# A change to a kernel

A Trainium2 kernel in Tile. Each change is traced through the code before it is run; then its result is given, and at the end why.

## The inputs

From the reference program:

~~~python
kernel_name = 'mk_adj_preln_d4_adj_128_f2ca2a'
~~~

The reference program's inputs, by name, type and shape:

~~~text
x: float32 [64, 256, 128]
adj: float32 [64, 256, 256]
L0_gnn_W: float32 [128, 128]
L0_gnn_b: float32 [128]
L1_gnn_att_w: float32 [256]
L1_gnn_att_b: float32 []
L2_gnn_W1: float32 [256, 128]
L2_gnn_b1: float32 [128]
L2_gnn_g1: float32 [128]
L2_gnn_be1: float32 [128]
L2_gnn_W2: float32 [256, 128]
L2_gnn_b2: float32 [128]
L2_gnn_g2: float32 [128]
L2_gnn_be2: float32 [128]
L3_gnn_ws0: float32 [128, 128]
L3_gnn_bs0: float32 [128]
L3_gnn_wd0: float32 [128, 128]
L3_gnn_bd0: float32 [128]
L3_gnn_wn0: float32 [128, 128]
L3_gnn_bn0: float32 [128]
L3_gnn_wu0: float32 [384, 128]
L3_gnn_bu0: float32 [128]
L3_gnn_ws1: float32 [128, 128]
L3_gnn_bs1: float32 [128]
L3_gnn_wd1: float32 [128, 128]
L3_gnn_bd1: float32 [128]
L3_gnn_wn1: float32 [128, 128]
L3_gnn_bn1: float32 [128]
L3_gnn_wu1: float32 [384, 128]
L3_gnn_bu1: float32 [128]
L3_gnn_ws2: float32 [256, 128]
L3_gnn_bs2: float32 [128]
L3_gnn_wd2: float32 [256, 128]
L3_gnn_bd2: float32 [128]
L3_gnn_wn2: float32 [256, 128]
L3_gnn_bn2: float32 [128]
L3_gnn_wu2: float32 [384, 128]
L3_gnn_bu2: float32 [128]
L3_gnn_ws3: float32 [384, 128]
L3_gnn_bs3: float32 [128]
L3_gnn_wd3: float32 [384, 128]
L3_gnn_bd3: float32 [128]
L3_gnn_wn3: float32 [384, 128]
L3_gnn_bn3: float32 [128]
L3_gnn_wu3: float32 [384, 128]
L3_gnn_bu3: float32 [128]
~~~

## The kernel

This version passes the check below. Parts that the changes do not touch are left out, as marked.

~~~python
from contextlib import ExitStack
import concourse.bass as bass
import concourse.tile as tile
from concourse import mybir
from concourse._compat import with_exitstack
from concourse.masks import make_identity
F32 = mybir.dt.float32
AF = mybir.ActivationFunctionType
ALU = mybir.AluOpType
AX = mybir.AxisListType
BF16 = mybir.dt.bfloat16
FP16 = mybir.dt.float16
P = 128
N = 256
NC = N // P
D = 128
GI = 8
GS = 4
IB, NIB = 32, 8
JB, NJB = 86, 3
NQ = P // IB
ROWS = P - IB
NT = NIB * NJB
NF = NC * NJB
CAP = 128
TB = 4
TE = 6
GAPL, GAPM, GAPE, SETL = 0.4, 0.2, 0.15, 1.0
MSGS = 4
LN_EPS = 1e-5
DEG_EPS = 1e-6
MIN_NORM = 1e-15
U_MAX = 1.0 - 2.0**-23
L2_EPS = 1e-12
SIG_MIN, SIG_MAX = -87.0, 43.0
TINY = 1e-12
def in_turn(main, side):
    got, live = [None, None], [main, side]
    while any(live):
        for n in (0, 0, 1):
            if live[n] is not None:
                try:
                    next(live[n])
                except StopIteration as e:
                    got[n], live[n] = e.value, None
    return got
class Graph:
    pass
class Clock:
    WINDOW, FED = 3.4133, 0.36
    AFTER = {"vector": 0.034, "scalar": 0.034, "gpsimd": 0.07, "tensor": 0.055, "sync": 0.06}
    SETS = {AF.Exp: "natural_log_exp_and_others", AF.Ln: "natural_log_exp_and_others"}
    SETS |= {AF.Gelu: "gelu_and_others", AF.Tanh: "gelu_and_others"}
    def __init__(self, tc):
        self.tc, self.nc = tc, tc.nc
        self.free, self.written, self.read = {}, {}, {}
        self.now = self.end = 0.0
        self.set = self.first = self.kind = self.issue = None
        self.data, self.shares, self.held = 0.0, False, [0.0, 0.0]
        self.window, self.fed, self.full = self.WINDOW, 0.0, True
    def __getattr__(self, name):
        return Engine(self, name, getattr(self.nc, name))
    def since(self, time):
        self.end = self.now = max(self.end, time)
    def cost(self, engine, name, begin, out, args, kw):
        def columns(x):
            n = 1
            for k in x.shape[1:]:
                n *= k
            return n
        n = columns(out)
        if engine == "vector":
            if name in ("tensor_reduce", "bn_stats"):
                n = columns(kw.get("in_", args[1] if len(args) > 1 else None))
            each = {"reciprocal": 0.0055, "tensor_tensor_scan": 0.002}.get(name, 0.00105)
            ends = 0.15 + 0.06 * sum(hasattr(x, "ap") and x.free_size() == 1 for x in args[2:])
            if name == "tensor_tensor" and args[1].dtype == FP16 or self.shares and name.startswith("tensor_scalar"):
                each /= 2
            elif name == "tensor_tensor_reduce":
                ends += 0.04
            ends += n * each
            return ends - 0.082, ends
        if engine == "scalar":
            func = kw.get("func", args[2] if len(args) > 2 else None)
            ends = 0.16 + n * 0.00085 + (0.04 if func else 0)
            ends += sum(0.09 for k in ("bias", "scale") if hasattr(kw.get(k), "shape"))
# ... lines 87 to 121 left out
        return max(0.4, moved), 1.7 + moved
    def could(self, time, engine, functions, shares):
        other = functions and functions != self.set
        if shares:
            time = max(time, self.held[engine == "vector"])
        return max(time, self.free.get(engine, 0.0)) + (SETL if other else 0.0)
    fill = None
    def keep_warm(self, begin):
        lhsT, rhs, out = self.fill
        gap = begin - self.free.get("tensor", 0.0)
        n = int((gap - GAPM) / GAPE) if gap > GAPL and begin > 100 else 0
        if any(end > self.free.get("tensor", 0.0) for end, _ in self.read.get(out.name, {}).values()):
            n = 0
        for _ in range(n):
            self.tc.keep_in_program_order(
                self.nc.tensor.matmul(out, lhsT=lhsT, rhs=rhs, start=False, stop=False, skip_group_check=True)
            )
            self.fed += rhs.shape[1]
    @staticmethod
    def box(x):
        (step, n), *free = x.ap
        p, f = divmod(x.offset, step) if step else (0, x.offset)
        return x.name, (p, p + n, f, f + 1 + sum(abs(k) * (m - 1) for k, m in free))
    @staticmethod
    def shared(engine, name, ins):
        wide = [x for x in ins if x.ap[1:] and (len(x.ap) > 2 or x.ap[1][1] > 1)]
        if engine == "gpsimd":
            return bool(wide) and name in ("tensor_tensor", "tensor_copy") and max(x.free_size() for x in wide) >= P
        if engine != "vector" or any(x.name.startswith(("bank", "pagg")) for x in ins):
            return False
        if name.startswith("tensor_scalar") or name == "tensor_copy":
            return True
        two = ("tensor_tensor", "scalar_tensor_tensor", "tensor_tensor_reduce")
        return name in two and len({x.dtype for x in ins}) == 1
    @staticmethod
    def meet(a, b):
        return a[0] < b[1] and b[0] < a[1] and a[2] < b[3] and b[2] < a[3]
    def took(self, engine, name, args, kw):
        tiles = [(k, x) for k, x in (*enumerate(args), *kw.items()) if hasattr(x, "shape") and hasattr(x, "name")]
        out = kw.get("out", args[0] if args else None)
        ins = [self.box(x) for k, x in tiles if k not in (0, "out", "accum_out")]
        outs = [self.box(x) for k, x in tiles if k in (0, "out", "accum_out")]
        begin = self.now
        after = self.AFTER[engine]
        for at, of in ((self.written, ins), (self.written, outs), (self.read, outs)):
            for name_, box in of:
                for other, (end, by) in at.get(name_, {}).items():
                    if (by != engine or of is ins and engine != "tensor") and self.meet(box, other):
                        begin = max(begin, end + after)
        self.data = max(self.data, begin)
        begin = max(begin, self.free.get(engine, 0.0))
        self.shares = self.shared(engine, name, [x for k, x in tiles if k not in (0, "out", "accum_out")])
        if self.shares:
            begin = max(begin, self.held[engine == "vector"])
        self.issue = begin
        if engine == "tensor" and self.fill:
            self.keep_warm(begin)
        busy, ends = self.cost(engine, name, begin, out, args, kw)
        self.free[engine] = begin + busy
        if self.shares:
            self.held[engine == "gpsimd"] = begin + ends
        for at, of in ((self.read, ins), (self.written, outs)):
            for name_, box in of:
                at.setdefault(name_, {})[box] = begin + ends, engine
        return begin + ends
class Engine:
    def __init__(self, clock, name, engine):
        self.clock, self.name, self.engine = clock, name, engine
    def __getattr__(self, op):
        f = getattr(self.engine, op)
        def issue(*args, **kw):
            c = self.clock
            func = kw.get("func", args[2] if self.name == "scalar" and len(args) > 2 else None)
            fresh, c.fresh = not c.first, (self.name, c.SETS.get(func))
            c.end = max(c.end, c.took(self.name, op, args, kw))
            if fresh:
                c.first = *c.fresh, c.shares
            return c.tc.keep_in_program_order(f(*args, **kw))
        return issue
class Sparse:
    def __init__(self, ctx, tc, w, most):
        self.tc, self.nc, self.w, self.most = tc, tc.nc, w, most
        self.const = ctx.enter_context(tc.tile_pool(name="const", bufs=1))
        self.nc = self.clock = Clock(tc)
        self.sb = ctx.enter_context(tc.tile_pool(name="sb", bufs=2))
        psum = bass.MemoryType.PSUM
        self.free = {"ps": 7, "psa": 1}
        for name, bufs in self.free.items():
            setattr(self, name, ctx.enter_context(tc.tile_pool(name=name, bufs=bufs, space=psum)))
        self.free |= {"msg": MSGS, "pre": 3}
        self.closed = {name: [0.0] * n for name, n in self.free.items()}
    def t(self, name, shape, bufs=None, dtype=F32):
        return self.sb.tile(shape, dtype, tag=name, name=name, bufs=bufs)
    def bank(self, pool, shape=(P, NC, N)):
        yield from self.take(pool.name)
        return pool.tile(list(shape), F32, tag="bank", name="bank")
    def take(self, name):
        while not self.closed[name]:
            yield
        time = self.closed[name].pop(0)
        if time > self.clock.end:
            self.clock.since(time)
            yield
    def close(self, pool):
        self.give(pool.name)
    def give(self, name):
        self.closed[name].append(self.clock.end)
    def c(self, name, shape, dtype=F32):
        return self.const.tile(shape, dtype, tag=name, name=name)
    def column(self, name, src, out=None):
        if out is None:
            out = self.c(name, [P, 1])
        self.nc.sync.dma_start(out=out, in_=src.rearrange("(p o) -> p o", o=1))
        return out
    def row(self, name, src, out=None):
        if out is None:
            out = self.c(name, [P, src.shape[0]])
        self.nc.sync.dma_start(out=out, in_=src.rearrange("(o f) -> o f", o=1).broadcast_to([P, src.shape[0]]))
        return out
    def matrix(self, name, src, pool=None):
        k = src.shape[0] // P
        out = (pool or self.const).tile([P, k, src.shape[1]], F32, tag=name, name=name)
        self.nc.sync.dma_start(out=out, in_=src.rearrange("(k p) n -> p k n", p=P))
        return out
    def full(self, name, shape, value):
        out = self.c(name, shape)
        self.nc.vector.memset(out, value)
        return out
    def mm(self, out, pairs):
        for n, (lhsT, rhs) in enumerate(pairs):
            self.nc.tensor.matmul(out, lhsT=lhsT, rhs=rhs, start=n == 0, stop=n == len(pairs) - 1)
    def pow(self, out, base, exponent):
        self.nc.gpsimd.tensor_tensor(out, base, exponent, ALU.pow)
    def rsqrt(self, out, base, least, op=ALU.add):
        self.nc.gpsimd.tensor_scalar(out, base, least, None, op)
        self.pow(out, out, self.mhalf[:, : out.shape[1]])
    def dot(self, out, a, b):
        junk = self.t("junk", [P, D], bufs=1)
        self.nc.vector.tensor_tensor_reduce(
            out=junk, in0=a, in1=b, scale=1.0, scalar=0.0, op0=ALU.mult, op1=ALU.add, accum_out=out
        )
    @staticmethod
    def over(row, n):
        return row.rearrange("p (o d) -> p o d", o=1).to_broadcast([P, n, row.shape[1]])
    @staticmethod
    def along(col, n):
        return col.rearrange("p (k o) -> p k o", o=1).to_broadcast([P, col.shape[1], n])
    @staticmethod
    def width(j):
        return min(JB, N - j * JB)
    def ready(self, n, part):
        return self.left[part] >= n and all(self.left[other] > n - k for other, k in self.behind[part])
    def at(self, n, part):
        times = [self.when.get((other, n - k), 0.0) for other, k in [(part, 1)] + self.behind[part]]
        return max(times)
    def leave(self, n, part):
        self.left[part] = n + 1
        self.when[part, n] = self.clock.end
    def together(self, n, pieces):
        ends = []
        def piece(one):
            yield from one
            ends.append(self.clock.end)
        self.live += [[self.clock.end, n, "", piece(one), None, self.clock.end] for one in pieces]
        while len(ends) < len(pieces):
            yield
        self.clock.since(max(ends))
    def enter(self, n, old, new):
        while not self.ready(n, new):
            yield
        self.leave(n, old)
        self.clock.since(self.at(n, new))
        yield
    def setup(self):
        nc, w = self.nc, self.w
        self.ident = self.c("ident", [P, P])
        make_identity(self.tc.nc, self.ident)
        self.ones = self.full("ones", [P, P], 1.0)
        self.half = self.full("half", [P, 2 * NC], 0.5)
        self.mhalf = self.full("mhalf", [P, NT], -0.5)
        self.setup_lanes()
        self.w0 = self.matrix("w0", w["L0_gnn_W"])
        self.b0 = self.row("b0", w["L0_gnn_b"])
        self.attw = self.c("attw", [P, 2])
        self.column(None, w["L1_gnn_att_w"][D : 2 * D], self.attw[:, 0:1])
        self.column(None, w["L1_gnn_att_w"][0:D], self.attw[:, 1:2])
        self.attb = self.row("attb", w["L1_gnn_att_b"])
        self.w1 = self.matrix("w1", w["L2_gnn_W1"])
# ... lines 310 to 327 left out
        self.pagg = self.psa.tile([P, 2, NC, D], F32, tag="pagg", name="pagg")
        nc.vector.memset(self.pagg, 0.0)
        self.clock.fill = self.identb, self.off[:, 0], self.pagg[:, 1].rearrange("p c d -> p (c d)")
    def products(self):
        nc = self.nc
        w1, b1, g1 = self.w1, self.b1, self.g1
        turned = self.table[:, 2, 6:, :]
        pt = self.ps.tile([P, 2, D], F32, tag="bank", name="bank")
# ... lines 336 to 339 left out
        pb = self.ps.tile([P, 4], F32, tag="bank", name="bank")
# ... lines 341 to 351 left out
        pq = self.ps.tile([P, D], F32, tag="bank", name="bank")
# ... lines 353 to 360 left out
        nc.vector.tensor_tensor(self.w1g, w1, self.over(g1, 2), ALU.mult)
    def fold(self):
        nc, w = self.nc, self.w
        self.wsd, self.bsd, self.wn, self.bu = [], [], [], []
        room = self.table.rearrange("p j i d -> p (j i d)")
        turn = 0
        def matrix(at, src):
            k = src.shape[0] // P
            out = room[:, at : at + src.shape[0]].rearrange("p (k n) -> p k n", k=k)
            nc.sync.dma_start(out=out, in_=src.rearrange("(k p) n -> p k n", p=P))
            return out
        for n in range(4):
# ... lines 373 to 384 left out
            for m, (s, part) in enumerate((("s", 0), ("d", 2), ("n", 1))):
# ... lines 386 to 420 left out
                yield
            self.wsd.append(wsd)
            self.bsd.append(bsd)
            self.wn.append(wn)
            self.bu.append(bu)
        nc.gpsimd.memset(self.table, 0.0)
        yield
        self.folded = True
        yield
    def setup_lanes(self):
# ... lines 431 to 435 left out
        for c in range(NC):
            cols = slice(c * P, (c + 1) * P)
            nc.vector.tensor_tensor(off[:, c, cols], off[:, c, cols], identb, ALU.subtract)
        self.off = off
        self.anew = self.c("anew", [P, NF * JB], BF16)
        nc.vector.memset(self.anew, 1.0)
        nc.vector.memset(self.anew[:, 0::JB], 0.0)
        lane1 = self.c("lane1", [P, CAP])
        incl = lane1
        nc.gpsimd.affine_select(
            out=incl, in_=self.ones, pattern=[[1, P]], compare_op=ALU.is_ge, fill=0.0, base=0, channel_multiplier=-1
        )
        for q in range(1, NQ):
            cols = slice(q * IB, (q + 1) * IB)
            nc.gpsimd.affine_select(
                out=incl[:, cols],
                in_=incl[:, cols],
                pattern=[[0, IB]],
                compare_op=ALU.is_ge,
                fill=0.0,
                base=-q * IB,
                channel_multiplier=1,
            )
        self.incl = self.c("inclb", [P, P], BF16)
        nc.vector.tensor_copy(self.incl, incl)
        self.excl = self.c("exclb", [P, P], BF16)
        nc.vector.tensor_tensor(self.excl, incl, self.ident, ALU.subtract)
        iota = dict(allow_small_or_imprecise_dtypes=True)
        self.lane = self.c("lane", [P, CAP], FP16)
        nc.gpsimd.iota(self.lane, [[1, CAP]], base=0, channel_multiplier=0, **iota)
        nc.gpsimd.iota(lane1, [[1, CAP]], base=1, channel_multiplier=0, **iota)
        nc.vector.memset(lane1[P - IB :], 1.0)
        self.lane1 = self.over(lane1, NJB)
        self.pos = []
        for n in range(2):
            pos = self.c(f"pos{n}", [P, NF, P], BF16)
            nc.vector.memset(pos, 0.0)
            for f in range(NF):
                for q in range(NQ):
                    rows = slice(q * IB, (q + 1) * IB)
                    nc.vector.tensor_copy(pos[rows, f, P - IB :], identb[rows, rows])
            self.pos.append(pos)
        self.entries = self.c("entries", [P, NJB, NIB, 2 * IB + 1])
        nc.gpsimd.memset(self.entries, 0.0)
        self.tiny = self.full("tiny", [P, 1], TINY)
        self.table = self.c("table", [P, NJB, NIB, D])
        self.near = self.c("near", [ROWS, NJB, D])
        nc.gpsimd.memset(self.near, 0.0)
        be1 = self.w["L2_gnn_be1"].rearrange("(o n d) -> o n d", o=1, n=1).broadcast_to([1, NJB, D])
        nc.sync.dma_start(out=self.near[JB : JB + 1], in_=be1)
        self.folded = False
        self.gathered = [0] * NJB
    def norm_scale(self, x, name):
        nc = self.nc
# ... lines 490 to 502 left out
    def pre_norm(self, x, name, extra=0, bufs=(1, 1)):
# ... lines 504 to 520 left out
        hT = self.t("hT" + name, [P, N], bufs=bufs[1])
        nc.scalar.copy(hT, pt)
        yield
        self.close(self.ps)
# ... lines 525 to 549 left out
        for a, of in enumerate((adj, g.adjT)):
# ... lines 551 to 557 left out
    def scaled(self, n, g):
# ... lines 559 to 565 left out
        binv = self.t("binv", [P, 2, N], bufs=1)
        nc.scalar.copy(binv, pb)
        yield
        self.close(self.ps)
        yield
        for k, of in enumerate((g.adjT, g.adj)):
            nc.gpsimd.tensor_tensor(of, of, self.over(binv[:, k, :], NC), ALU.mult)
            yield
    def lanes(self, n, g):
# ... lines 575 to 579 left out
        yield
        rank = self.t("rank", [P, NF, JB], dtype=BF16)
        nc.vector.tensor_tensor_scan(
            rank.rearrange("p f j -> p (f j)"), self.anew, mask.rearrange("p c j -> p (c j)"), 0.0, ALU.mult, ALU.add
        )
        yield
        po = yield from self.bank(self.ps, (P, 2, NF))
        self.mm(po[:, 0, :], [(self.excl, rank[:, :, JB - 1])])
        self.mm(po[:, 1, :], [(self.incl, rank[:, :, JB - 1])])
        yield
        at = self.t("at", [P, 2, NF])
        nc.vector.tensor_copy(at, po)
        yield
        lim = self.t("lim", [P, 2, NF])
        nc.vector.tensor_scalar_add(lim[:, 0, :], po[:, 0, :], -0.25)
        yield
        nc.vector.tensor_scalar_add(lim[:, 1, :], po[:, 1, :], -0.75)
        yield
        self.close(self.ps)
        nc.vector.tensor_tensor(self.most, self.most, at[:, 1, :], ALU.max)
        yield
        yield from self.enter(n, "lanes", "places")
        pos = self.pos[n % 2]
        maskb = mask.rearrange("p c (b j) -> p (c b) j", j=JB)
        for f in range(NF):
            nc.vector.scalar_tensor_tensor(
                pos[:, f, :JB], rank[:, f, :], at[:, 0, f : f + 1], maskb[:, f, :], ALU.add, ALU.mult
            )
            yield
            if f % 2:
                yield
        held = self.t("held", [P, NF, CAP], bufs=1, dtype=FP16)
        own = self.t("own", [P, NF, CAP], dtype=BF16)
        for f in range(NF):
            nc.vector.tensor_scalar(
                held[:, f, :], self.lane, lim[:, 0, f : f + 1], lim[:, 1, f : f + 1], ALU.max, ALU.min
            )
            yield
            if f % 2:
                yield
        nc.vector.tensor_tensor(own, held, self.over(self.lane, NF), ALU.is_equal)
        yield
        yield from self.enter(n, "places", "hot")
        g.hot = self.t("hot", [P, NT, CAP], bufs=3)
        g.tgt = self.t("tgt", [P, NT, IB + 1], bufs=3, dtype=BF16)
        nc.gpsimd.memset(g.tgt[:, :, IB:], 1.0)
        yield
        def block_row(i):
            c, q = divmod(i, NQ)
            rows = slice(q * IB, (q + 1) * IB)
            pr = yield from self.bank(self.ps, (P, NJB, CAP))
            for j in range(NJB):
                f = c * NJB + j
                self.mm(pr[:, j, :], [(pos[rows, f, :], own[rows, f, :])])
            yield
            nc.vector.tensor_tensor(g.hot[:, i * NJB : (i + 1) * NJB, :], pr, self.lane1, ALU.is_equal)
            yield
            self.close(self.ps)
            yield
        def targets(q):
            rows = slice(q * IB, (q + 1) * IB)
            pr = yield from self.bank(self.ps, (P, NC, NJB, IB))
            for c in range(NC):
                for j in range(NJB):
                    f = c * NJB + j
                    self.mm(pr[:, c, j, :], [(own[rows, f, :], pos[rows, f, P - IB :])])
            yield
            nc.scalar.copy(g.tgt.rearrange("p (c q j) t -> p c q j t", c=NC, q=NQ)[:, :, q, :, :IB], pr)
            yield
            self.close(self.ps)
            yield
        yield from self.together(n, [block_row(i) for i in range(NIB)] + [targets(q) for q in range(NQ)])
    def layer0(self, n, g):
        nc = self.nc
        x = g.x
        _, hT = yield from self.pre_norm(x, "0")
        psup = yield from self.bank(self.ps, (P, NC, D))
        for c in range(NC):
            self.mm(psup[:, c, :], [(hT[:, c * P : (c + 1) * P], self.w0[:, 0, :])])
        yield
        sup = self.t("h0", [P, NC, D], bufs=1)
        nc.vector.tensor_tensor(sup, psup, self.along(g.nrm, D), ALU.mult)
        yield
        self.close(self.ps)
        yield
        pout = yield from self.bank(self.ps, (P, NC, D))
        for c in range(NC):
            self.mm(pout[:, c, :], [(g.adjT[:, k, c * P : (c + 1) * P], sup[:, k, :]) for k in range(NC)])
        yield
        y = self.t("hT0", [P, N], bufs=1).rearrange("p (c d) -> p c d", c=NC)
        for c in range(NC):
            nc.vector.scalar_tensor_tensor(y[:, c, :], pout[:, c, :], g.nrm[:, c : c + 1], self.b0, ALU.mult, ALU.add)
            yield
        self.close(self.ps)
        neg = self.t("h0", [P, NC, D], bufs=1)
        nc.vector.tensor_scalar_min(neg, y, 0.0)
        yield
        nc.scalar.activation(neg, neg, AF.Exp)
        yield
        g.x1 = self.t("x1", [P, NC, D], bufs=3)
        nc.vector.scalar_tensor_tensor(g.x1, y, 0.0, x, ALU.max, ALU.add)
        yield
        nc.vector.scalar_tensor_tensor(g.x1, neg, -1.0, g.x1, ALU.add, ALU.add)
        yield
# ... lines 684 to 745 left out
        pr = yield from self.bank(self.ps)
# ... lines 747 to 750 left out
        rows = self.t("rows", [P, 2, N])
# ... lines 752 to 761 left out
        def gate():
            for c in range(NC):
                nc.vector.tensor_scalar(z[:, c, :], ni, neg[:, c, 0:1], SIG_MAX, ALU.add, ALU.min)
                yield
            nc.scalar.activation(z, z, AF.Exp)
            yield
            nc.scalar.activation(z, z, AF.Ln, bias=1.0)
            yield
# ... lines 770 to 905 left out
    def messages(self, pre, m, rs):
        nc = self.nc
        nc.vector.tensor_tensor(m, pre, self.along(rs, D), ALU.mult)
        yield
        self.close(self.ps)
        self.give("pre")
        yield
        nc.scalar.activation(m, m, AF.Gelu)
        yield
    def squares(self, out, of):
        junk = self.t("junka", [P, N], bufs=1)[:, :D]
        self.nc.scalar.activation(junk[: of.shape[0]], of, AF.Square, accum_out=out)
    def layer2(self, n, g):
        nc = self.nc
        x = g.x2
        _, hT = yield from self.pre_norm(x, "2", bufs=(1, 2))
        own = self.t("mown", [P, NC, D])
# ... lines 923 to 927 left out
        def turned():
            pt = yield from self.bank(self.ps, (P, N))
            self.mm(pt, [(self.q, hT)])
            yield
            nc.scalar.activation(t2, pt, AF.Identity, bias=self.qb)
            yield
            self.close(self.ps)
            yield
        def near_squares():
            pa = yield from self.bank(self.ps, (P, NJB, D))
            for j in range(NJB):
                w = self.width(j)
                self.mm(pa[:w, j, :], [(hT[:, j * JB : j * JB + w], self.w1[:, 0, :])])
            yield
            for j in range(NJB):
                w = self.width(j)
                self.squares(a2[:w, j : j + 1], pa[:w, j, :])
                yield
            self.close(self.ps)
            yield
        def far_squares():
            pc = yield from self.bank(self.ps, (P, NC, D + 1))
            for c in range(NC):
                self.mm(pc[:, c, :], [(hT[:, c * P : (c + 1) * P], self.w1c)])
            yield
            for c in range(NC):
                self.squares(c2[:, c : c + 1], pc[:, c, :D])
                yield
            nc.vector.scalar_tensor_tensor(c2, pc[:, :, D], self.b1sq, c2, ALU.add, ALU.add)
            yield
            self.close(self.ps)
            yield
        def diagonal():
            po = yield from self.bank(self.ps, (P, NC, D))
            for c in range(NC):
                self.mm(po[:, c, :], [(hT[:, c * P : (c + 1) * P], self.w1own)])
            yield
            nc.vector.tensor_tensor(own, po, self.over(self.b1, NC), ALU.add)
            yield
            self.close(self.ps)
            yield
            for c in range(NC):
                self.squares(var[:, NT + c : NT + c + 1], own[:, c, :])
                yield
        def sources():
            pa = yield from self.bank(self.ps, (P, NJB, D))
            for j in range(NJB):
                w = self.width(j)
                self.mm(pa[:w, j, :], [(hT[:, j * JB : j * JB + w], self.w1g[:, 0, :])])
            yield
            a = self.near
            w = self.width(NJB - 1)
            b1 = self.over(self.b1g, NJB)
            nc.vector.tensor_tensor(a[:JB, : NJB - 1], pa[:JB, : NJB - 1], b1[:JB, : NJB - 1], ALU.add)
            yield
            nc.vector.tensor_tensor(a[:w, NJB - 1], pa[:w, NJB - 1], self.b1g[:w], ALU.add)
            yield
            self.close(self.ps)
            for j in range(NJB):
                while self.gathered[j] < NC * n or not self.folded:
                    yield
                near = a[:, j].rearrange("p (o d) -> p o d", o=1).to_broadcast([ROWS, NIB, D])
                nc.sync.dma_start(out=table[:ROWS, j], in_=near)
                yield
        def targets():
            pc = yield from self.bank(self.ps, (P, NC, D))
            for c in range(NC):
                self.mm(pc[:, c, :], [(hT[:, c * P : (c + 1) * P], self.w1g[:, 1, :])])
            yield
            far = self.t("far", [P, NC * D], bufs=1)
            nc.scalar.copy(far, pc.rearrange("p c d -> p (c d)"))
            yield
            self.close(self.ps)
            while min(self.gathered) < NC * n or not self.folded:
                yield
            for q in range(NQ):
                of = self.over(far, NJB)[q * IB : (q + 1) * IB]
                rows = table[ROWS:, :, q * NC : (q + 1) * NC].rearrange("p j c d -> p j (c d)")
                nc.sync.dma_start(out=rows, in_=of)
                yield
        yield from self.together(n, [turned(), near_squares(), far_squares()])
        yield from self.enter(n, "layer2", "pairs")
        def adjacent(js):
# ... lines 1011 to 1016 left out
            for k, j in enumerate(js):
                w = self.width(j)
                nc.scalar.copy(entries[:w, j, :, :IB], pt[:w, k, :].rearrange("p (i t) -> p i t", t=IB))
                yield
            self.close(self.ps)
# ... lines 1022 to 1039 left out
        def far():
            for q in range(NQ):
                of = c2[q * IB : (q + 1) * IB].rearrange("p (o c) -> p o c", o=1).to_broadcast([IB, NJB, NC])
                nc.scalar.copy(entries[P - IB :, :, q::NQ, 2 * IB], of)
                yield
        yield from self.together(n, [f(js) for f in (adjacent, sums) for js in ((0, 1), (2,))] + [far()])
        g.wgt = self.t("wgt", [P, NT, IB], bufs=2)
        def entries_of(t0):
            pq = yield from self.bank(self.ps, (P, TE, 2 * IB + 1))
            for t in range(t0, t0 + TE):
                i, j = divmod(t, NJB)
                self.mm(pq[:, t - t0, :], [(g.hot[:, t, :], entries[:, j, i, :])])
            yield
            tgt = g.tgt[:, t0 : t0 + TE, :]
            nc.vector.tensor_tensor(g.wgt[:, t0 : t0 + TE, :], pq[:, :, :IB], tgt[:, :, :IB], ALU.mult)
            yield
            own2 = self.t("own2", [P, TE, IB + 1])
            nc.vector.tensor_tensor(own2, pq[:, :, IB:], tgt, ALU.mult)
            yield
            self.close(self.ps)
            nc.vector.tensor_reduce(var[:, t0 : t0 + TE], own2, AX.X, ALU.add)
            yield
        yield from self.together(n, [entries_of(t0) for t0 in range(0, NT, TE)] + [sources(), targets(), diagonal()])
        rs = self.t("rs2", [P, NT + NC])
        nc.vector.tensor_scalar(rs, var, 0.0, D * LN_EPS, ALU.max, ALU.add)
        yield
        nc.scalar.activation(rs, rs, AF.Ln)
        yield
        std = self.t("std", [P, NT])
        nc.scalar.activation(std, rs[:, :NT], AF.Exp, scale=0.5)
        yield
        nc.scalar.activation(rs, rs, AF.Exp, scale=-0.5)
        yield
        pt = yield from self.bank(self.ps, (P, P))
        nc.tensor.transpose(pt[:NT], std, self.ident)
        yield
        stdT = self.t("stdT", [NT, P])
        nc.scalar.copy(stdT, pt[:NT])
        yield
        self.close(self.ps)
        nc.sync.dma_start(out=g.hot[JB : JB + 1], in_=stdT)
        yield
        yield from self.enter(n, "pairs", "messages")
        g.sums = 0
        pagg = self.pagg[:, 0]
        def own_messages():
            for c in range(NC):
                nc.vector.scalar_tensor_tensor(
                    own[:, c, :], own[:, c, :], rs[:, NT + c : NT + c + 1], self.g1, ALU.mult, ALU.mult
                )
                yield
            nc.vector.tensor_tensor(own, own, self.over(self.be1, NC), ALU.add)
            yield
            nc.scalar.activation(own, own, AF.Gelu)
            yield
        def block_sums(c, j):
            ts = [(c * NQ + q) * NJB + j for q in range(NQ)]
            yield from self.take("pre")
            pre = yield from self.bank(self.ps, (P, TB, CAP))
            for q, t in enumerate(ts):
                self.mm(pre[:, q, :], [(g.hot[:, t, :], table[:, j, q * NC + c, :])])
            self.gathered[j] += 1
            yield
            yield from self.take("msg")
# ... lines 1104 to 1116 left out
            yield
        yield from self.together(n, [block_sums(c, j) for j in range(NJB) for c in range(NC)] + [own_messages()])
        while not self.ready(n, "update"):
            yield
        agg = self.t("agg", [P, NC, D], bufs=1)
        for c in range(NC):
            nc.vector.scalar_tensor_tensor(
                agg[:, c, :], own[:, c, :], g.diag[:, c : c + 1], pagg[:, c, :], ALU.mult, ALU.add
            )
            yield
# ... lines 1127 to 1131 left out
        aggT = self.t("aggT", [P, N], bufs=1)
        nc.scalar.copy(aggT, pt)
        yield
        self.close(self.ps)
        yield
        pu = yield from self.bank(self.ps, (P, NC, D))
        for c in range(NC):
            cols = slice(c * P, (c + 1) * P)
            self.mm(pu[:, c, :], [(hT[:, cols], self.w2[:, 0, :]), (aggT[:, cols], self.w2[:, 1, :])])
        yield
        y = self.t("agg", [P, NC, D], bufs=1)
        nc.vector.tensor_tensor(y, pu, self.over(self.b2, NC), ALU.add)
        yield
        self.close(self.ps)
# ... lines 1146 to 1154 left out
    def layer3(self, n, g):
        nc = self.nc
        x = g.x3
        _, hT = yield from self.pre_norm(x, "3", bufs=(1, 2))
        f = [hT]
        for k in range(4):
# ... lines 1161 to 1185 left out
            else:
# ... lines 1187 to 1194 left out
                xo = self.t("xo", [P, NC, D], bufs=1)
                nc.vector.tensor_tensor(xo, po, self.over(self.bu[k], NC), ALU.add)
                yield
                self.close(self.ps)
# ... lines 1199 to 1202 left out
        yield
        nc.sync.dma_start(out=g.out.rearrange("(c p) d -> p c d", p=P), in_=xo)
        yield
    def load(self, n, g, x, adj, out):
        nc = self.nc
        g.x, g.adj, g.out = self.t("x", [P, NC, D]), self.t("adj", [P, NC, N], bufs=7), out[n]
        nc.sync.dma_start(out=g.adj, in_=adj[n].rearrange("(c p) n -> p c n", p=P))
        nc.sync.dma_start(out=g.x, in_=x[n].rearrange("(c p) d -> p c d", p=P))
        yield
    def run(self, x, adj, out, B):
        def point(one):
            at = []
            while hasattr(one, "gi_frame") and one.gi_frame:
                at.append((one.gi_code.co_name, one.gi_frame.f_lineno))
                one = one.gi_yieldfrom
            return tuple(at)
        first = {}
        layers = {
            "load": (lambda n, g: self.load(n, g, x, adj, out), "load"),
            "adjacency": (self.adjacency, "adjacency"),
            "scaled": (self.scaled, "scaled"),
            "layer0": (self.layer0, "layer0"),
            "lanes": (self.lanes, "hot"),
            "layer1": (self.layer1, "map"),
            "layer2": (self.layer2, "update"),
            "layer3": (self.layer3, "end"),
        }
        self.behind = {
            "load": [("end", 7), ("layer0", 2)],
            "adjacency": [("load", 0), ("layer0", 2), ("end", 6)],
            "scaled": [("pairs", 0)],
            "layer0": [("adjacency", 0), ("map", 3)],
            "lanes": [("load", 0), ("places", 2)],
            "places": [("hot", 2)],
            "hot": [("messages", 3), ("pairs", 3)],
            "layer1": [("layer0", 0), ("ball", 2), ("map", 3)],
            "ball": [("map", 2)],
            "map": [("update", 3)],
            "layer2": [("map", 0), ("update", 2)],
            "pairs": [("hot", 0), ("messages", 2)],
            "messages": [],
            "update": [("end", 2)],
            "layer3": [("update", 0), ("scaled", 0)],
            "end": [],
        }
        graphs = [Graph() for _ in range(B)]
        clock = self.clock
        loaded = self.load(0, graphs[0], x, adj, out)
        next(loaded)
        self.setup()
        self.left = dict.fromkeys(self.behind, 0)
        self.when = {}
        begun = dict.fromkeys(layers, 0)
        lead = {}
        live = self.live = [[clock.end, -1, "", self.fold(), None, clock.end]]
        live.append([clock.end, 0, "load", loaded, "load", clock.end])
        begun["load"] = 1
        while self.left["end"] < B:
            for name, (layer, last) in layers.items():
                n = begun[name]
                if n < B and self.ready(n, name):
                    live.append([self.at(n, name), n, name, layer(n, graphs[n]), last, self.at(n, name)])
                    begun[name] += 1
            points = [point(one[3]) for one in live]
            begin = [clock.could(one[0] + lead.get(p, 0.0), *first.get(p, (None, None, False))) for one, p in zip(live, points)]
            soon = min(begin) + 0.05
            k = min((k for k in range(len(live)) if begin[k] <= soon), key=lambda k: (live[k][1], begin[k]))
            one = live[k]
            clock.now, clock.end = min(one[0], one[5]), one[0]
            clock.data = 0.0
            clock.first = clock.issue = None
            over = next(one[3], live) is live
            if clock.first:
                first[points[k]] = clock.first
                lead[points[k]] = clock.data - one[0]
                one[5] = clock.issue
            else:
                one[5] = clock.end
            one[0] = max(clock.end, one[0] + 0.02)
            if over:
                clock.end = one[0]
                live.remove(one)
                if one[4]:
                    self.leave(one[1], one[4])
class Dense:
    def __init__(self, ctx, tc, w):
        self.tc, self.nc, self.w = tc, tc.nc, w
        self.const = ctx.enter_context(tc.tile_pool(name="const", bufs=1))
        self.sb = ctx.enter_context(tc.tile_pool(name="sb", bufs=2))
        self.pair = ctx.enter_context(tc.tile_pool(name="pair", bufs=1))
        self.big = ctx.enter_context(tc.tile_pool(name="big", bufs=2))
        self.ps = ctx.enter_context(tc.tile_pool(name="ps", bufs=4, space=bass.MemoryType.PSUM))
        self.psr = ctx.enter_context(tc.tile_pool(name="psr", bufs=2, space=bass.MemoryType.PSUM))
        self.setup()
    def t(self, name, shape, pool=None, bufs=None):
        return (pool or self.sb).tile(shape, F32, tag=name, name=name, bufs=bufs)
    def kept(self, name, shape):
        return self.t(name, shape, bufs=1)
    def bank(self):
        return self.ps.tile([P, NC, N], F32, tag="bank", name="bank")
    def c(self, name, shape):
        return self.const.tile(shape, F32, tag=name, name=name)
    def column(self, name, src):
        out = self.c(name, [P, 1])
        self.nc.sync.dma_start(out=out, in_=src.rearrange("(p o) -> p o", o=1))
        return out
    def row(self, name, src, out=None):
        if out is None:
            out = self.c(name, [P, src.shape[0]])
        self.nc.sync.dma_start(out=out, in_=src.rearrange("(o f) -> o f", o=1).broadcast_to([P, src.shape[0]]))
        return out
    def matrix(self, name, src):
        k = src.shape[0] // P
        out = self.c(name, [P, k, src.shape[1]])
        self.nc.sync.dma_start(out=out, in_=src.rearrange("(k p) n -> p k n", p=P))
        return out
    def full(self, name, shape, value):
        out = self.c(name, shape)
        self.nc.vector.memset(out, value)
        return out
    def setup(self):
# ... lines 1324 to 1331 left out
        self.attw = self.c("attw", [P, 2])
        nc.sync.dma_start(out=self.attw[:, 0:1], in_=w["L1_gnn_att_w"][0:D].rearrange("(p o) -> p o", o=1))
        nc.sync.dma_start(out=self.attw[:, 1:2], in_=w["L1_gnn_att_w"][D : 2 * D].rearrange("(p o) -> p o", o=1))
        self.attb = self.row("attb", w["L1_gnn_att_b"])
        self.w1 = self.matrix("w1", w["L2_gnn_W1"])
# ... lines 1337 to 1369 left out
    def mm(self, out, pairs):
        for n, (lhsT, rhs) in enumerate(pairs):
            self.nc.tensor.matmul(out, lhsT=lhsT, rhs=rhs, start=n == 0, stop=n == len(pairs) - 1)
    def pow(self, out, base, exponent):
        self.nc.gpsimd.tensor_tensor(out, base, exponent, ALU.pow)
    def rsqrt(self, out, x, tmp):
        nc = self.nc
        nc.scalar.activation(out, x, AF.Sqrt)
        yield
        nc.vector.reciprocal(out, out)
        yield
        nc.gpsimd.tensor_tensor(tmp, x, out, ALU.mult)
        yield
        nc.vector.scalar_tensor_tensor(tmp, tmp, -0.5, out, ALU.mult, ALU.mult)
        nc.vector.scalar_tensor_tensor(out, tmp, 1.5, out, ALU.add, ALU.mult)
    def normalize(self, out, x, relu=False):
        nc = self.nc
        part = self.t("lnpart", [P, NC, 8])
# ... lines 1388 to 1402 left out
        for c in range(NC):
            if relu:
                nc.vector.tensor_scalar(out[:, c, :D], out[:, c, :D], rs[:, c : c + 1], 0.0, ALU.mult, ALU.max)
            else:
                nc.vector.tensor_scalar_mul(out[:, c, :D], out[:, c, :D], rs[:, c : c + 1])
    def pre_norm(self, x, ones=False):
        nc = self.nc
        h = self.t("h1" if ones else "h", [P, NC, D + ones])
        if ones:
            nc.vector.memset(h[:, :, D:], 1.0)
        yield from self.normalize(h, x, relu=True)
# ... lines 1414 to 1421 left out
    def spread(self, out, cols):
        for c, col in enumerate(cols):
            self.mm(out[:, c * P : (c + 1) * P], [(col.to_broadcast([P, P]), self.ident)])
    def layer0(self, x, adj, adjT):
        nc = self.nc
        _, hT = yield from self.pre_norm(x)
        deg = self.t("deg", [P, NC])
        nc.vector.tensor_reduce(deg, adj, AX.X, ALU.add, apply_absolute_value=True)
        nc.vector.tensor_scalar_add(deg, deg, DEG_EPS)
        nrm = self.t("nrm", [P, NC])
        self.pow(nrm, deg, self.mhalf)
        yield
        psup = self.bank()
        sup = self.t("sup", [P, NC, D])
        for c in range(NC):
            self.mm(psup[:, c, :D], [(hT[:, c * P : (c + 1) * P], self.w0[:, 0, :])])
            nc.vector.tensor_scalar_mul(sup[:, c, :], psup[:, c, :D], nrm[:, c : c + 1])
        yield
        pout = self.bank()
        y = self.t("y", [P, NC, D])
        for c in range(NC):
            self.mm(
                pout[:, c, :D],
                [(adjT[:, k, c * P : (c + 1) * P], sup[:, k, :]) for k in range(NC)],
            )
            nc.vector.scalar_tensor_tensor(y[:, c, :], pout[:, c, :D], nrm[:, c : c + 1], self.b0, ALU.mult, ALU.add)
            yield
        neg = self.t("neg", [P, NC, D])
        nc.vector.tensor_scalar_min(neg, y, 0.0)
        nc.scalar.activation(neg, neg, AF.Exp)
        yield
        xo = self.t("x1", [P, NC, D])
        nc.vector.scalar_tensor_tensor(xo, y, 0.0, x, ALU.max, ALU.add)
        nc.vector.scalar_tensor_tensor(xo, neg, -1.0, xo, ALU.add, ALU.add)
        return xo
    def layer1(self, x, adjT):
        nc = self.nc
        F = NC * N
# ... lines 1460 to 1599 left out
    def dot(self, out, a, b, junk):
        self.nc.vector.tensor_tensor_reduce(
            out=junk, in0=a, in1=b, scale=1.0, scalar=0.0, op0=ALU.mult, op1=ALU.add, accum_out=out
        )
    def layer2_front(self, x):
        nc = self.nc
        _, hT = yield from self.pre_norm(x)
# ... lines 1607 to 1637 left out
    def layer2_messages(self, adj_rows, front):
        nc = self.nc
        _, _, a, cc, rsd = front
        agg = self.t("agg", [P, N])
        junk = self.t("junk2", [P, N])
        def summed(i0, z, ab):
            for g in range(GI):
                self.dot(agg[:, i0 + g : i0 + g + 1], z[:, g, :], ab[:, g, :], junk)
                if g % 2:
                    yield
        before = None
        for i0 in range(0, N, GI):
# ... lines 1650 to 1652 left out
            for g0 in range(0, GI, GS):
                pr = self.psr.tile([P, GS, N], F32, tag="pr", name="pr")
# ... lines 1655 to 1666 left out
    def layer2_tail(self, front, agg):
# ... lines 1668 to 1685 left out
        return xo
    def inverse_norms(self, rows, name):
        nc = self.nc
        s = self.t("l2s", [P, NC])
# ... lines 1690 to 1704 left out
    def layer3(self, x, adj, adjT, rinv, cinv):
        nc = self.nc
        _, hT = yield from self.pre_norm(x)
# ... lines 1708 to 1745 left out
        return xo
    def load(self, b, x, adj, x_dram, adj_dram):
        self.nc.sync.dma_start(out=x, in_=x_dram[b].rearrange("(c p) d -> p c d", p=P))
        self.nc.sync.dma_start(out=adj, in_=adj_dram[b].rearrange("(c p) n -> p c n", p=P))
# ... lines 1750 to 1765 left out
    def messages(self, b, adj_dram, front):
        def adj_rows(i0):
            return adj_dram[b, i0 : i0 + GI, :].rearrange("(o g) n -> o g n", o=1).broadcast_to([P, GI, N])
        return self.layer2_messages(adj_rows, front[0])
    def tail(self, b, out, front, agg):
        x = yield from self.layer2_tail(front[0], agg)
        x = yield from self.layer3(x, *front[1])
        self.nc.sync.dma_start(out=out[b].rearrange("(c p) d -> p c d", p=P), in_=x)
@with_exitstack
def net_kernel(ctx: ExitStack, tc: tile.TileContext, ins, out: bass.AP):
    x, adj = ins["x"], ins["adj"]
    B = x.shape[0]
    nc = tc.nc
    kept = ctx.enter_context(tc.tile_pool(name="kept", bufs=1))
    most = kept.tile([P, NF], F32, tag="most", name="most")
# ... lines 1781 to 1783 left out
    one = kept.tile([P, 2], F32, tag="one", name="one")
    nc.vector.tensor_reduce(one[:, 0:1], most, AX.X, ALU.max)
    nc.gpsimd.partition_all_reduce(one[:, 1:2], one[:, 0:1], P, bass.bass_isa.ReduceOp.max)
    over = kept.tile([P, 1], mybir.dt.int32, tag="over", name="over")
    nc.vector.tensor_scalar(over, one[:, 1:2], float(CAP), None, ALU.is_gt)
    over = nc.values_load(over[0:1, 0:1], min_val=0, max_val=1)
# ... lines 1790 to 1798 left out
_INS = ["x", "adj", "L0_gnn_W", "L0_gnn_b", "L1_gnn_att_w", "L1_gnn_att_b"]
_INS += [f"L2_gnn_{n}" for n in ("W1", "b1", "g1", "be1", "W2", "b2", "g2", "be2")]
_INS += [f"L3_gnn_{n}{i}" for i in range(4) for n in ("ws", "bs", "wd", "bd", "wn", "bn", "wu", "bu")]
def kernel(**inputs):
# ... lines 1803 to 1806 left out
    arrays, args = {}, {}
    for name in _INS:
        a = _np.atleast_1d(_np.ascontiguousarray(inputs[name]))
        arrays[f"in_{name}_dram"] = a
        args[name] = nc.dram_tensor(f"in_{name}_dram", a.shape, mybir.dt.from_np(a.dtype), kind="ExternalInput").ap()
    out = nc.dram_tensor("out_0_dram", inputs["x"].shape, F32, kind="ExternalOutput").ap()
# ... lines 1813 to 1817 left out
~~~

## The check

Each version is built for the chip and then run in the instruction-level simulator with its race detector on. The run must end, and the outputs must be finite and agree with the reference within bounds. A version can fail by a data race, a semaphore race, a deadlock, NaN or inf, wrong values, a read of memory that it has not written, or a refusal by the build. The simulator fills memory that was never written with NaN and refuses most reads of bytes that still belong to an earlier tile. Tile gives a tile its slot at its first write; tiles of one tag take their slots in the order in which the code first writes them, while other ready work may be reordered; a deadlock over slots is found when the kernel is built.

## Change 1, to the kernel above

~~~diff
--- before.py
+++ after.py
@@ -19,6 +19,7 @@
 IB, NIB = 32, 8
 JB, NJB = 86, 3
 NQ = P // IB
+SIDE = 2
 ROWS = P - IB
 NT = NIB * NJB
 NF = NC * NJB
@@ -193,7 +194,9 @@
             c = self.clock
             func = kw.get("func", args[2] if self.name == "scalar" and len(args) > 2 else None)
             fresh, c.fresh = not c.first, (self.name, c.SETS.get(func))
-            c.end = max(c.end, c.took(self.name, op, args, kw))
+            end = c.took(self.name, op, args, kw)
+            if self.name != "sync":
+                c.end = max(c.end, end)
             if fresh:
                 c.first = *c.fresh, c.shares
             return c.tc.keep_in_program_order(f(*args, **kw))
@@ -278,14 +281,18 @@
         self.left[part] = n + 1
         self.when[part, n] = self.clock.end
     def together(self, n, pieces):
+        yield from self.begun(n, pieces)
+    def begun(self, n, pieces):
         ends = []
         def piece(one):
             yield from one
             ends.append(self.clock.end)
-        self.live += [[self.clock.end, n, "", piece(one), None, self.clock.end] for one in pieces]
-        while len(ends) < len(pieces):
-            yield
-        self.clock.since(max(ends))
+        self.live += [[self.clock.end, n, "", piece(one), None, self.clock.end, None, None] for one in pieces]
+        def joined():
+            while len(ends) < len(pieces):
+                yield
+            self.clock.since(max(ends))
+        return joined()
     def enter(self, n, old, new):
         while not self.ready(n, new):
             yield
@@ -624,31 +631,41 @@
         g.tgt = self.t("tgt", [P, NT, IB + 1], bufs=3, dtype=BF16)
         nc.gpsimd.memset(g.tgt[:, :, IB:], 1.0)
         yield
-        def block_row(i):
-            c, q = divmod(i, NQ)
-            rows = slice(q * IB, (q + 1) * IB)
-            pr = yield from self.bank(self.ps, (P, NJB, CAP))
+        def block_rows(ii):
+            prs = []
+            for _ in ii:
+                pr = yield from self.bank(self.ps, (P, NJB, CAP))
+                prs.append(pr)
             for j in range(NJB):
-                f = c * NJB + j
-                self.mm(pr[:, j, :], [(pos[rows, f, :], own[rows, f, :])])
-            yield
-            nc.vector.tensor_tensor(g.hot[:, i * NJB : (i + 1) * NJB, :], pr, self.lane1, ALU.is_equal)
-            yield
-            self.close(self.ps)
-            yield
-        def targets(q):
-            rows = slice(q * IB, (q + 1) * IB)
-            pr = yield from self.bank(self.ps, (P, NC, NJB, IB))
-            for c in range(NC):
-                for j in range(NJB):
-                    f = c * NJB + j
+                for i, pr in zip(ii, prs):
+                    c, q = divmod(i, NQ)
+                    rows, f = slice(q * IB, (q + 1) * IB), c * NJB + j
+                    self.mm(pr[:, j, :], [(pos[rows, f, :], own[rows, f, :])])
+            yield
+            for i, pr in zip(ii, prs):
+                nc.vector.tensor_tensor(g.hot[:, i * NJB : (i + 1) * NJB, :], pr, self.lane1, ALU.is_equal)
+                yield
+                self.close(self.ps)
+            yield
+        def targets(qq):
+            prs = []
+            for _ in qq:
+                pr = yield from self.bank(self.ps, (P, NC, NJB, IB))
+                prs.append(pr)
+            for f in range(NF):
+                c, j = divmod(f, NJB)
+                for q, pr in zip(qq, prs):
+                    rows = slice(q * IB, (q + 1) * IB)
                     self.mm(pr[:, c, j, :], [(own[rows, f, :], pos[rows, f, P - IB :])])
             yield
-            nc.scalar.copy(g.tgt.rearrange("p (c q j) t -> p c q j t", c=NC, q=NQ)[:, :, q, :, :IB], pr)
-            yield
-            self.close(self.ps)
-            yield
-        yield from self.together(n, [block_row(i) for i in range(NIB)] + [targets(q) for q in range(NQ)])
+            tgt = g.tgt.rearrange("p (c q j) t -> p c q j t", c=NC, q=NQ)
+            for q, pr in zip(qq, prs):
+                nc.scalar.copy(tgt[:, :, q, :, :IB], pr)
+                yield
+                self.close(self.ps)
+            yield
+        rows = [block_rows(range(i, i + SIDE)) for i in range(0, NIB, SIDE)]
+        yield from self.together(n, rows + [targets(range(q, q + SIDE)) for q in range(0, NQ, SIDE)])
     def layer0(self, n, g):
         nc = self.nc
         x = g.x
@@ -1059,7 +1076,8 @@
             self.close(self.ps)
             nc.vector.tensor_reduce(var[:, t0 : t0 + TE], own2, AX.X, ALU.add)
             yield
-        yield from self.together(n, [entries_of(t0) for t0 in range(0, NT, TE)] + [sources(), targets(), diagonal()])
+        filled = self.begun(n, [sources(), targets()])
+        yield from self.together(n, [entries_of(t0) for t0 in range(0, NT, TE)] + [diagonal()])
         rs = self.t("rs2", [P, NT + NC])
         nc.vector.tensor_scalar(rs, var, 0.0, D * LN_EPS, ALU.max, ALU.add)
         yield
@@ -1079,6 +1097,7 @@
         self.close(self.ps)
         nc.sync.dma_start(out=g.hot[JB : JB + 1], in_=stdT)
         yield
+        yield from filled
         yield from self.enter(n, "pairs", "messages")
         g.sums = 0
         pagg = self.pagg[:, 0]
@@ -1254,27 +1273,31 @@
         self.when = {}
         begun = dict.fromkeys(layers, 0)
         lead = {}
-        live = self.live = [[clock.end, -1, "", self.fold(), None, clock.end]]
-        live.append([clock.end, 0, "load", loaded, "load", clock.end])
+        live = self.live = [[clock.end, -1, "", self.fold(), None, clock.end, None, None]]
+        live.append([clock.end, 0, "load", loaded, "load", clock.end, None, None])
         begun["load"] = 1
         while self.left["end"] < B:
             for name, (layer, last) in layers.items():
                 n = begun[name]
                 if n < B and self.ready(n, name):
-                    live.append([self.at(n, name), n, name, layer(n, graphs[n]), last, self.at(n, name)])
+                    live.append([self.at(n, name), n, name, layer(n, graphs[n]), last, self.at(n, name), None, None])
                     begun[name] += 1
-            points = [point(one[3]) for one in live]
-            begin = [clock.could(one[0] + lead.get(p, 0.0), *first.get(p, (None, None, False))) for one, p in zip(live, points)]
+            for one in live:
+                if one[6] is None:
+                    one[6] = point(one[3])
+                    one[7] = lead.get(one[6], 0.0), first.get(one[6], (None, None, False))
+            begin = [clock.could(one[0] + one[7][0], *one[7][1]) for one in live]
             soon = min(begin) + 0.05
             k = min((k for k in range(len(live)) if begin[k] <= soon), key=lambda k: (live[k][1], begin[k]))
             one = live[k]
+            p, one[6] = one[6], None
             clock.now, clock.end = min(one[0], one[5]), one[0]
             clock.data = 0.0
             clock.first = clock.issue = None
             over = next(one[3], live) is live
             if clock.first:
-                first[points[k]] = clock.first
-                lead[points[k]] = clock.data - one[0]
+                first[p] = clock.first
+                lead[p] = clock.data - one[0]
                 one[5] = clock.issue
             else:
                 one[5] = clock.end
~~~

### Trace

1. Hunks in order.
   - `SIDE = 2`: a Python constant.
   - `Engine.issue`: a `sync` call no longer raises `c.end`. It touches no buffer.
   - `together`/`begun`: the pieces enter `self.live` as eight-element lists, and the join becomes a returned generator.
   - `lanes`: `block_rows(ii)` and `targets(qq)` take two `ps` banks each and alternate matmuls between them. They touch `pr`, `g.hot`, `g.tgt`, `pos`, `own`.
   - `layer2`: `sources()` and `targets()` start beside `entries_of` and `diagonal`, but are joined later. They touch `near`, `far`, `table`.
   - `yield from filled` goes after the `stdT` DMA and before `enter(n, "pairs", "messages")`.
   - `run`: `point` and the learned lead are cached in `one[6]` and `one[7]`.

2. The clock. Does leaving out a DMA's modelled end remove a real wait? `took` still runs and still records `written`, `read` and `free`; only `c.end` stays lower. `c.end` feeds `give`, `leave`, `since` and the choice of generator. The emitted instruction is the same `f(*args, **kw)`, and Tile derives its semaphores from the accesses. Only the order in which pieces are traced can change, so steps 4 to 8 must hold for any such order.

3. Python of the join. Is `begun` itself a generator, which would postpone the append? Its only `yield` statements sit inside `piece` and `joined`, so it is a plain function: `self.live += ...` happens at the call and `joined()` comes back. `together` does `yield from self.begun(n, pieces)`, so its callers see the old behaviour. In `run` the name `begun` is a local dictionary; the method is reached as `self.begun`, so they do not collide. All printed appends have eight elements. `one[6]` is cleared for the chosen entry before `next`, and an unchosen generator has not moved, so its cached point remains true. A stale lead in `one[7]` affects only a time estimate and, through it, which generator is chosen next. `first[p]` and `lead[p]` use the saved point.

4. Row pairs, indices. The trips are `range(0,2)`, `range(2,4)`, `range(4,6)`, `range(6,8)`.
   - First: i=0 gives c=0, q=0, rows 0:32; i=1 gives q=1, rows 32:64. With j=0,1,2, f=0,1,2 for both.
   - Middle: i=4 gives c=1, q=0, f=3,4,5; i=5 gives rows 32:64 with the same f.
   - Last: i=6 and i=7 give rows 64:96 and 96:128, c=1.
   The comparisons fill `g.hot[:, 0:3]` through `g.hot[:, 21:24]`, all 24 slots. In `targets`, q=0,1 and then 2,3 each cover f=0..5, with c, j = divmod(f,3). Every column of `pr` is written before `nc.scalar.copy` reads it. Inside both functions `rows` is assigned locally, so the outer list `rows` does not leak in.

5. Do the alternating matmuls collide in PSUM? The neighbours now use rows 0:32 and 32:64, which are different row tiles. The Trainium skill's page on PSUM warns that two row tiles may not write one bank at once, and TensorE queue order alone does not protect that. Here each row group writes its own `pr`. One `block_rows` tile holds 3*128*4 = 1536 bytes and one `targets` tile 2*3*32*4 = 768 bytes, each padded to a 2 KiB bank. Two live tiles occupy two banks. Each matmul has `start=True`, `stop=True` and nothing accumulates afterwards, so clearing of bits within a bank does no harm. The next user of a released bank must wait for the Vector or Scalar reader. A fill matmul goes to `pagg`, the separate `psa` bank, through the full array. No bank is shared.

6. Hold and wait for banks. Can the pairs exhaust `ps`? There are 4 + 2 = 6 pieces, each needing two of 7 banks. If all six hold one, one bank remains, and a piece that gets it finishes and gives back two. Could two graphs be in this stage, making twelve? `ready` demands `self.left["hot"] >= n`, and `hot` is left only when the preceding `lanes` ends, so one graph at a time is there. Can another piece hold the seventh for ever? The printed users take one bank and close it without asking for another: `scaled`, `layer0`, `turned`, `entries_of`, `diagonal`. `block_sums` takes `pre`, a bank, then `msg`; `messages` closes the bank and gives `pre`. Its remaining lines are left out, as are parts of `adjacency`, `layer1` and `distances`; whether any holds two banks is not shown. On the printed lines a seventh bank always returns.

7. Tile slots behind that count. The first `pr` may be created before another piece creates and writes a bank. The slot comes at the first write, and taken tokens number at most 7, so written unclosed tiles number at most 7. Each `close` follows the last read of its own `pr` in emitted order: the first is closed after its comparison, the second after its own. Since the token is returned only then, a later first write stands behind the releasing read on every queue. This closes the cycle question for `bank`.

8. Delayed join in `layer2`. Does anything between need the table? `rs` reads `var`, filled by `entries_of` and `diagonal`, both still in `together`. `std`, `stdT` and the DMA into `g.hot[JB : JB + 1]` do not read `table`, `near` or `far`. That DMA follows every `entries_of` matmul reading `g.hot`, and Tile orders the write after those reads. `block_sums` starts only after `yield from filled`, so all DMAs into `table` are emitted before its matmuls. For n=0 the gate is `gathered[j] < 0 or not self.folded`; for n=1 it waits for 2 reads of slice j; for the last B-1 it waits for 2*(B-1). Those reads come from earlier graphs already in messages, so the gate does not depend on graph n.

9. Could graph n+1 overwrite `near` or `far` (one slot) early? Its `sources` starts after entering `pairs`, which needs `left["pairs"] >= n+1`. That count rises in `enter(n, "pairs", "messages")`, behind the join. All DMA reads of graph n are therefore emitted first, and Tile adds the waits. `sources` and `targets` call `close` before their waiting loops, so they hold no bank while delayed.

10. Other rotating tags under a new order. `own2` has two slots and four `entries_of` pieces, with a yield between write and reduce. Could a third write precede the first reduce? Four pieces admit it in principle. By the clock model the write lasts about 0.36 and the Vector queue frees 0.082 earlier, so a second piece can slip in; then the first reduce is ready and equal begins go to the earlier list entry. Pieces keep their list order, so the usual order is write, write, reduce. A reordered bank arrival is not excluded by the lines, but none is established. `held` and `own` stay behind unchanged `places`/`hot` gates.

11. Weighing. The riskiest new access is the pair of concurrent row-tile writes in `block_rows`; separate `pr` tiles close it. The early start of the table DMAs is closed by `yield from filled`. What remains is a schedule-dependent hang through banks or `own2`, not shown by any printed line. The forecast is that the version runs to the end with unchanged values.

Verdict before the run: it passes the check (chance of passing: 80 in 100).

### Result

The version passed the check.

## Why change 1 passed

A near version failed with a data race:

~~~text
PsumBankConflict: PSUM bank conflict (core 0): PE WRITE(bank_346) and the earlier PE WRITE(bank_346) both use PSUM bank 3, partitions 0-31, and nothing orders them: the earlier instruction is PE instruction #26 and engine PE is only synchronized with PE instructions through #23. PSUM collision: two Tensor Engine matmuls from different row tiles (stationary operands at SBUF partitions 0 and 32, tiling mode 32x128) write the same PSUM bank quadrant (partitions 0-127 and 0-127) without ordering. The PE array runs different row tiles of one tiling mode concurrently; on trn2 this is NRT error 1004 (PSUM_COLLISION) at 4 or more fp32 columns per matmul and silently wrong sums at 1-2 columns.
[cut]
~~~

From that version to this one (the hunks that bear on the fault; 2 others are left out):

~~~diff
--- before.py
+++ after.py
@@ -631,31 +632,39 @@
         nc.gpsimd.memset(g.tgt[:, :, IB:], 1.0)
         yield
-        hot = g.hot.rearrange("p (c q j) l -> p c q j l", c=NC, q=NQ)
-        def block_column(c, j):
-            pr = yield from self.bank(self.ps, (P, NQ, CAP))
-            f = c * NJB + j
-            for q in range(NQ):
-                rows = slice(q * IB, (q + 1) * IB)
-                self.mm(pr[:, q, :], [(pos[rows, f, :], own[rows, f, :])])
-            yield
-            nc.vector.tensor_tensor(hot[:, c, :, j, :], pr, self.lane1, ALU.is_equal)
-            yield
-            self.close(self.ps)
-            yield
-        def targets(c):
-            pr = yield from self.bank(self.ps, (P, NQ, NJB, IB))
+        def block_rows(ii):
+            prs = []
+            for _ in ii:
+                pr = yield from self.bank(self.ps, (P, NJB, CAP))
+                prs.append(pr)
             for j in range(NJB):
-                f = c * NJB + j
-                for q in range(NQ):
+                for i, pr in zip(ii, prs):
+                    c, q = divmod(i, NQ)
+                    rows, f = slice(q * IB, (q + 1) * IB), c * NJB + j
+                    self.mm(pr[:, j, :], [(pos[rows, f, :], own[rows, f, :])])
+            yield
+            for i, pr in zip(ii, prs):
+                nc.vector.tensor_tensor(g.hot[:, i * NJB : (i + 1) * NJB, :], pr, self.lane1, ALU.is_equal)
+                yield
+                self.close(self.ps)
+            yield
+        def targets(qq):
+            prs = []
+            for _ in qq:
+                pr = yield from self.bank(self.ps, (P, NC, NJB, IB))
+                prs.append(pr)
+            for f in range(NF):
+                c, j = divmod(f, NJB)
+                for q, pr in zip(qq, prs):
                     rows = slice(q * IB, (q + 1) * IB)
-                    self.mm(pr[:, q, j, :], [(own[rows, f, :], pos[rows, f, P - IB :])])
-            yield
-            tgt = g.tgt[:, c * NQ * NJB : (c + 1) * NQ * NJB, :IB]
-            nc.scalar.copy(tgt, pr.rearrange("p q j t -> p (q j) t"))
-            yield
-            self.close(self.ps)
-            yield
-        columns = [block_column(c, j) for c in range(NC) for j in range(NJB)]
-        yield from self.together(n, columns + [targets(c) for c in range(NC)])
+                    self.mm(pr[:, c, j, :], [(own[rows, f, :], pos[rows, f, P - IB :])])
+            yield
+            tgt = g.tgt.rearrange("p (c q j) t -> p c q j t", c=NC, q=NQ)
+            for q, pr in zip(qq, prs):
+                nc.scalar.copy(tgt[:, :, q, :, :IB], pr)
+                yield
+                self.close(self.ps)
+            yield
+        rows = [block_rows(range(i, i + SIDE)) for i in range(0, NIB, SIDE)]
+        yield from self.together(n, rows + [targets(range(q, q + SIDE)) for q in range(0, NQ, SIDE)])
     def layer0(self, n, g):
         nc = self.nc
~~~

The riskiest access is the alternation of row tiles in `for i, pr in zip(ii, prs)`. Neighbouring matmuls read `pos[rows, f, :]` at partitions 0 and 32 (or 64 and 96), so they can run concurrently in the array. What keeps this legal is that `prs` takes one bank per `i` through `self.bank`, and `targets(qq)` likewise takes one per `q`. Within one `pr`, every matmul uses the same 32 rows. A later user of a bank comes after its `tensor_tensor` or `scalar.copy` reader, so TensorE first waits for that reader.

The near version put all four `q` into one `pr`: `self.mm(pr[:, q, :], ...)` in `block_column`, and `pr[:, q, j, :]` in `targets(c)`. Its message names that fault: two PE writes to `bank_346`, bank 3, stationary operands at partitions 0 and 32, the earlier write being PE instruction #26, while PE is synchronized only through #23. Both old functions fit, and the message does not say which one wrote. Different columns do not help, since the message counts a bank and quadrant.

The rule is in the message and on the Trainium skill's PSUM page, which says different row tiles must not write one bank and quadrant at the same time. `yield from filled` keeps the matmuls of `block_sums` behind the early table DMAs. Behaviour on a chip is not run.

The trace in hindsight. The forecast was right, and step 5 decided it. Step 2 is false in "Only the order in which pieces are traced can change". `keep_warm` computes `n = int((gap - GAPM) / GAPE)` from the modelled begin, so the number of fill matmuls can change too. They write only `pagg[:, 1]`. Step 6's "a seventh bank always returns" rests on left-out lines: `block_sums` holds a bank while it takes `msg`, and the code that gives `msg` back is not printed. The pass settles the doubts of steps 6 and 10 (banks, and `own2` with two slots for four pieces) for the built schedule only.

To carry over. When matmuls from different 32-row groups are interleaved to run side by side and write the same PSUM quadrant, check that each row group writes its own PSUM bank until the reader releases it; disjoint columns of one bank are not enough.
